# A change to a kernel

A Trainium2 kernel in raw Bass for eight cores. Each change is traced through the code before it is run; then its result is given, and at the end why.

## The inputs

From the reference program:

~~~python
kernel_name = 'mk_seq_postln_d2_jaxref_r8_812db2'
~~~

The reference program's inputs, by name, type and shape, before any split over the cores:

~~~text
L0_attn_x: float32 [4, 512, 512]
L0_attn_wq: float32 [512, 4096]
L0_attn_wk: float32 [512, 1024]
L0_attn_wv: float32 [512, 1024]
L0_attn_wo: float32 [4096, 512]
L0_ffn_w12: float32 [1024, 512]
L0_ffn_b12: float32 [1024]
L0_ffn_w3: float32 [512, 512]
L0_ffn_b3: float32 [512]
L1_attn_w_attn: float32 [512, 1536]
L1_attn_b_attn: float32 [1536]
L1_attn_w_proj: float32 [512, 512]
L1_attn_b_proj: float32 [512]
L1_ffn_w12: float32 [1024, 512]
L1_ffn_b12: float32 [1024]
L1_ffn_w3: float32 [512, 512]
L1_ffn_b3: float32 [512]
~~~

## The kernel

This version passes the check below. Parts that the changes do not touch are left out, as marked.

~~~python
import numpy as np
import concourse.bass as bass
from concourse import mybir
from contextlib import ExitStack
P = 128
CORES = 8
BATCH, SEQ, HID = 4, 512, 512
SHARE = CORES // BATCH
TT = SEQ // P
HC = HID // P
GROUPS, QH, HD = 8, 4, 128
L0_SCALE = float(HD) ** -0.5
# ... lines 13 to 27 left out
for _g in range(2, GROUPS):
# ... lines 29 to 33 left out
SLOPES = ((2.0 ** (-2.0 ** (-(np.log2(H1) - 3)))) ** np.arange(1, H1 + 1, dtype=np.float32)).astype(np.float32)
# ... lines 35 to 37 left out
def build(nc, x, xT, weights, b12, b12_rows, battn, bias_rows, rope, mask0, rel, ident, headscale, out):
# ... lines 39 to 41 left out
    with ctx:
        def sb(name, shape, dt=f32):
            return ctx.enter_context(nc.sbuf_tensor(name, shape, dt))
        def sem(name):
            return ctx.enter_context(nc.semaphore(name))
# ... lines 47 to 60 left out
        work = sb("work", [P, 5, 512])
# ... lines 62 to 83 left out
        cos_t, sin_t = tables[:, 0:SEQ], tables[:, SEQ:2 * SEQ]
        mask_t = tables[:, 2 * SEQ:3 * SEQ].rearrange("p (a k) -> p a k", a=2)
        bv_row, q_raw = tables[:, 0:HID], tables[:, HID:HID + OWN]
        work_all = work[:, :, :].rearrange("p a k -> p (a k)")
# ... lines 88 to 99 left out
        bank = [ctx.enter_context(nc.psum_tensor(f"bank{i}", [P, 512], f32)) for i in range(8)]
        A, S, T, O = bank[0:2], bank[2:4], bank[4:6], bank[6:8]
        SC, PJ = bank[0:3], bank[3]
        s_ident = sem("identity_loaded")
        s_rope = sem("rotary_and_mask_loaded")
        s_const = sem("constants_loaded")
        s_rel = sem("distances_loaded")
        s_hb = sem("halved_bias_ready")
        s_x = sem("x_loaded")
        s_xraw = [sem(f"x_transposed_loaded{c}") for c in range(HC)]
        s_x0_h = sem("x_transposed_high_done")
        s_x0 = sem("x_transposed_ready")
        s_stage = [sem(f"stage_full{i}") for i in range(2)]
        s_high = sem("weights_high_done")
        s_high0 = sem("first_weights_high_done")
        s_split = [sem(f"weights_split{i}") for i in range(2)]
        s_bias = sem("bias_row_loaded")
        s_bv = sem("value_bias_row_loaded")
        s_biased = sem("residual_biased")
        s_store = sem("out_stored")
        s_ln = sem("layernorm_done")
        s_tr = sem("xT_bank_full")
# ... lines 122 to 136 stand in the diff
        s_q = sem("q_ready")
        s_vT = sem("vT_copied")
        s_v_h = sem("v_high_done")
        s_v = sem("v_ready")
        s_masked = sem("scores_masked")
        s_exp = sem("exp_done")
        s_recip = sem("reciprocals_ready")
        s_p = sem("probs_ready")
        s_pT_h = sem("pT_high_done")
        s_pT = sem("pT_ready")
        s_aT_h = sem("aT_high_done")
        s_aT = sem("aT_ready")
        s_wo_last = sem("last_out_bank_full")
        s_whole = sem("last_out_added")
        s_up = sem("ffn_up_bank_full")
        s_tanh = sem("ffn_tanh_done")
        s_g = sem("gated_done")
        s_g_h = sem("gated_high_done")
        s_gT = sem("gated_ready")
        s_down = sem("ffn_down_bank_full")
        s_added = sem("ffn_down_added")
# ... lines 158 to 191 left out
        c_dve = sem("vector_chain")
        s_seen = {e: sem(f"wait_passed_{e}") for e in ("dve", "pool")}
        N_ROPE, N_CONST = 3, 3
        LAST = GROUPS - 1
# ... lines 196 to 205 left out
        def after(eng, s, count):
            if count > 0:
                eng.wait_ge(s, count)
# ... lines 209 to 240 left out
        def _(sp):
            def load_half(name, i):
                m = LOAD_NO[name]
                cols = LOADS[m][2] // 2
                after(sp, s_split[i], m)
# ... lines 246 to 249 left out
            def load_bias(k, used):
                after(sp, s_biased, used)
                sp.dma_start(bias_t[:, :], bias_rows[k]).then_inc(s_bias, 16)
            def stack(c):
                def move(dst, src, r):
                    for i, part in enumerate(src):
                        to, rows = slice(PR * i, PR * (i + 1)), slice(PR * r, PR * (r + 1))
                        sp.dma_start(word(dst[to, r]), word(part[rows, :, :])).then_inc(s1_stack[c % 2][r], 16)
                k_h1, k_l1 = k1[c % 2]
                sp.wait_ge(s1_k, c + 1)
                after(sp, s1_s, CU * (c - 1))
                keys = k_stack[c % 2].rearrange("p r (a k) -> p r a k", a=2)
                ahead = 1 if c < 2 else PAIRS
                for r in range(ahead):
                    move(keys, (k_h1, k_l1, k_h1), r)
                sp.wait_ge(s1_q, 2 * c + 2)
                for r in range(PAIRS):
                    move(q_stack[c % 2], (q1_h, q1_h, q1_l), r)
                    if r + ahead < PAIRS:
                        move(keys, (k_h1, k_l1, k_h1), r + ahead)
# ... lines 270 to 278 left out
            for dst, src in ((cos_t, rope[0]), (sin_t, rope[1]), (mask_t, mask0)):
                sp.dma_start(dst, src).then_inc(s_rope, 16)
# ... lines 281 to 284 left out
            for dst, src in ((headscale_t[:, :, :], headscale), (battn_t[:, :], battn), (b12_t[:, :], b12)):
                sp.dma_start(dst, src).then_inc(s_const, 16)
# ... lines 287 to 290 left out
            sp.wait_ge(s_masked, 16 * GROUPS)
# ... lines 292 to 295 left out
            stack(0)
            load("proj1")
            load_bias(2, 6)
            stack(1)
            load("up1b")
            stack(2)
            load("down1")
            stack(3)
# ... lines 304 to 310 left out
        def _(pool):
            def split(name):
                m = LOAD_NO[name]
                for i in range(2):
                    key, part, src = split_parts(name, i)
                    pool.wait_ge(s_stage[i], 16 * m + 16)
                    pool.sem_inc(s_seen["pool"], 1)
                    nc.gpsimd.tensor_copy(w_h[key][:, part], src).then_inc(s_high, 1)
                    pool.wait_ge(s_high, 2 * (m - EARLY) + i + 1)
                    nc.gpsimd.tensor_tensor(w_l[key][:, part], src, word(w_h[key][:, part]), ALU.subtract) \
                        .then_inc(s_split[i], 1)
            def add_bias(k, transposed, tiles):
                pool.wait_ge(s_bias, 16 * k + 16)
                pool.wait_ge(s_tr, transposed)
                for t in tiles:
                    nc.gpsimd.tensor_tensor(xn[:, t, :], xn[:, t, :], bias_t[:, :], ALU.add).then_inc(s_biased, 1)
            def add_own_bias(i):
# ... lines 328 to 330 left out
                nc.gpsimd.tensor_tensor(xn[:, t, :], xn[:, t, :], bias_t[:, :], ALU.add).then_inc(s_biased, 1)
            for name, _, _ in LOADS[EARLY:LOAD_NO["query1"]]:
                if name[0] in "kqo" and name[-1] in "234567" and len(name) <= 3:
                    g = int(name[-1]) - 2
                    if name[0] == "k":
                        pool.wait_ge(s_a[0], 3 * g + 2)
                    elif name[0] == "q":
                        pool.wait_ge(s_a[1], 3 * g + 3)
                    else:
                        pool.wait_ge(s_o[1], 4 * g + 4)
                elif name in ("up0a", "up0b"):
                    pool.wait_ge(s_a[1], 3 * (LAST - (name == "up0a")) + 3)
                elif name == "down0":
                    pool.wait_ge(s_o[1], 4 * (LAST - 1) + 4)
                elif name == "key1":
                    pool.wait_ge(s_a[0], 3 * LAST + 2)
# ... lines 347 to 364 left out
            for i, t in enumerate(OWN_TILES):
                pool.wait_ge(s2_tr, 2 * i + 2)
                nc.gpsimd.tensor_tensor(xn[:, t, :], xn[:, t, :], bias_t[:, :], ALU.add).then_inc(s_biased, 1)
        def three(out_ap, ah, al, bh, bl, first=True, last=True, skip=False):
            nc.tensor.matmul(out_ap, ah, bh, start=first, stop=False, skip_group_check=skip)
            nc.tensor.matmul(out_ap, ah, bl, start=False, stop=False, skip_group_check=skip)
            return nc.tensor.matmul(out_ap, al, bh, start=False, stop=last, skip_group_check=skip)
        def project(out_ap, name, width, col, moving, each=None, chunks=range(HC)):
            key, off = slot_of(name)
            for c in chunks:
                if each:
                    each(c)
                a = off + c * width + col
                last = three(out_ap, w_h[key][:, a:a + P], w_l[key][:, a:a + P],
                             moving(xT_h, c), moving(xT_l, c), c == 0, c == HC - 1)
            return last
        def all_tokens(part, c):
            return part[:, c, :]
        def own_tokens(part, c):
            return part[:, c, :].rearrange("p (y a s) -> p y a s", y=2, a=4)[:, :, 0:4:3, :]
        def down(out_ap, name, lo, chunks=range(4)):
            key, _ = slot_of(name)
            for c in chunks:
                last = three(out_ap, aT_h[:, c, lo:lo + P], aT_l[:, c, lo:lo + P],
                             w_h[key][:, c * 512:(c + 1) * 512], w_l[key][:, c * 512:(c + 1) * 512],
                             c == 0, c == 3)
            return last
# ... lines 392 to 397 stand in the diff
            def weights_ready(name):
                for i in range(2):
                    pe.wait_ge(s_split[i], LOAD_NO[name] + 1)
            def transpose_x(ev):
                ln, tiles, _ = TRANSPOSES[ev]
                after(pe, s_xT, 2 * ev)
                for i, t in enumerate(tiles):
                    pe.wait_ge(s_ln, LN_DONE[ln] + i + 1)
                    for c in range(HC):
                        at = (c % 2) * 256 + i * P
                        last = nc.tensor.transpose(T[c // 2][:, at:at + P], xn[:, t, c * P:(c + 1) * P], ident_t[:, :])
                        if i == 1 and c % 2:
                            last.then_inc(s_tr, 1)
            def xT_chunk(ev):
                def each(c):
                    if c % 2 == 0:
                        pe.wait_ge(s_xT, 2 * ev + c // 2 + 1)
                return each
            def project_early(out_ap, name, width, moving, ev):
                w, _ = slot_of(name)
                for c in range(HC):
                    if c % 2 == 0:
                        pe.wait_ge(s_tr_h, 2 * ev + c // 2 + 1)
                    a = slice(c * width, c * width + P)
                    nc.tensor.matmul(out_ap, w_h[w][:, a], moving(xT_h, c), start=c == 0, stop=False)
                    nc.tensor.matmul(out_ap, w_l[w][:, a], moving(xT_h, c), start=False, stop=False)
                for c in range(HC):
                    xT_chunk(ev)(c)
                    nc.tensor.matmul(out_ap, w_h[w][:, c * width:c * width + P], moving(xT_l, c), start=False,
                                     stop=c == HC - 1)
            def l0_step(n):
                front, back = n < GROUPS, n > 0
                n1, p, pb = n - 1, n % 2, (n - 1) % 2
                def x_chunk(c):
                    pe.wait_ge(s_x0, c + 1)
                    pe.wait_ge(s_split[c // 2], 1)
                def q_chunk(c):
                    pe.wait_ge(s_split[c // 2], 2)
# ... lines 436 to 452 stand in the diff
                    pe.wait_ge(s_q, 4 * n + h + 1)
                    if h == 0:
                        pe.wait_ge(s_k, n + 1)
                    for i in range(TT):
                        if i % 2 == 0:
                            after(pe, s_s_free[i // 2], 4 * n + h)
                        lo = P if i == 0 else 0
                        k0 = (i - 1) * P + lo
                        last = three(S[i // 2][:, (i % 2) * 256 + lo:(i % 2) * 256 + 256],
                                     q_h[:, h % 2, i * P:(i + 1) * P], q_l[:, h % 2, i * P:(i + 1) * P],
                                     k_h[:, p, k0:(i + 1) * P], k_l[:, p, k0:(i + 1) * P])
                        if i % 2 == 1:
                            last.then_inc(s_s[i // 2], 1)
                def transposes(n, h):
                    if n == 0 and h == 0:
                        pe.wait_ge(s_ident, 16)
                    pe.wait_ge(s_p, 4 * n + h + 1)
                    for b in range(2):
                        after(pe, s_t_free[b], (5 * n + h + (h > 0)) if b == 0 else (4 * n + h))
                        for k, (i, j) in enumerate(T_BLOCKS[b]):
# ... lines 473 to 476 left out
                def v_transposes():
                    pe.wait_ge(s_vT, n + 1)
                    after(pe, s_t_free[0], 5 * n + 1)
                    for t in range(TT):
                        last = nc.tensor.transpose(T[0][:, t * P:(t + 1) * P], work[:, 4, t * P:(t + 1) * P],
                                                   ident_t[:, :])
                    last.then_inc(s_t[0], 1)
                def pv(n, h):
# ... lines 485 to 488 left out
                    after(pe, s_o_free[b], 4 * n + h // 2)
# ... lines 490 to 493 left out
                                     pT_h[:, h % 2, seg], pT_l[:, h % 2, seg], j == 0, j == 3, skip=True)
                    last.then_inc(s_o[b], 1)
                def wo_tile(t):
                    b = t % 2
                    if t == 0:
                        weights_ready(f"o{n1}")
                        pe.wait_ge(s_aT, 4 * n1 + 3)
                    after(pe, s_o_free[b], 4 * n1 + 2 + t // 2)
                    if t == 0:
                        down(O[b][:, :], f"o{n1}", 0, range(3))
                        pe.wait_ge(s_aT, 4 * n1 + 4)
                        down(O[b][:, :], f"o{n1}", 0, (3,)).then_inc(s_o[b], 1)
                    else:
                        down(O[b][:, :], f"o{n1}", t * P).then_inc(s_o[b], 1)
                def wo_last(t, chunks):
                    for c in chunks:
                        if t == 0:
                            pe.wait_ge(s_aT, 4 * n1 + c + 1)
                        last = down(bank[t][:, :], f"o{n1}", t * P, (c,))
                    if chunks[-1] == HC - 1:
                        last.then_inc(s_wo_last, 1)
# ... lines 515 to 529 stand in the diff
                    q(n, 0)
                if back:
                    transposes(n1, 3)
                    if not front:
                        wo_chunk(0)
                    pv(n1, 2)
                if front and n != 1:
                    v(n)
                if front:
                    q(n, 1)
                if back:
                    if not front:
                        wo_chunk(1)
                    pv(n1, 3)
                if front:
                    scores(0)
                    q(n, 2)
                if back and not front:
                    wo_chunk(2)
                    wo_chunk(3)
                    for t in HALF_TILES[1]:
                        wo_last(t, range(QH))
                elif back:
                    wo_tile(0)
                if front:
                    scores(1)
                    if not back:
                        q(n, 3)
                    transposes(n, 0)
                    if not back:
                        k(1)
                if back and front:
                    wo_tile(1)
                if front:
                    if back:
                        q(n, 3)
                    v_transposes()
                    scores(2)
                    if not back:
                        q(1, 0)
                if back and front:
                    wo_tile(2)
                if front:
                    transposes(n, 1)
                if back and n < LAST:
                    wo_tile(3)
                if front:
# ... lines 577 to 579 left out
                if front:
                    pv(n, 0)
                    if not back:
                        v(1)
                    transposes(n, 2)
            def ffn_up(f, ms):
# ... lines 586 to 588 left out
                for m in ms:
# ... lines 590 to 592 left out
                    after(pe, s_g, 4 * (f - 1) + m + 1)
# ... lines 594 to 598 left out
            def ffn_down(f, chunks):
# ... lines 600 to 602 left out
                after(pe, s_added, f)
# ... lines 604 to 627 left out
            def l1_keys(c, chunks):
                if chunks[0] == 0:
                    pe.wait_ge(s1_qraw, c)
                    after(pe, s1_aT, c - 2)
# ... lines 632 to 645 left out
            def l1_scores(u):
# ... lines 647 to 652 left out
                after(pe, s1_masked, u - 2)
# ... lines 654 to 658 left out
            def l1_transposes(u):
                pe.wait_ge(s1_exp, u + 1)
                after(pe, s1_pT[u % 2], u // 2)
# ... lines 662 to 667 left out
            def l1_pv(u):
# ... lines 669 to 672 left out
                if g == 0 or u == group_end(g - 1):
                    after(pe, s1_nat, g - 1)
# ... lines 675 to 722 left out
            def own_up(i, half, parts=(0, 1)):
# ... lines 724 to 728 left out
                after(pe, s2_add, (half + 1) * i)
# ... lines 730 to 759 left out
            for n in range(GROUPS + 1):
# ... lines 761 to 814 left out
            own_up(0, 1, (1,))
            own_up(1, 0)
            own_gated_transposes(0, 0)
            own_gated_transposes(0, 1)
            own_up(1, 1)
            own_down(0, range(2))
            own_gated_transposes(1, 0)
            own_down(0, range(2, HC))
            own_gated_transposes(1, 1)
            own_down(1, range(HC))
        @block.scalar
        def _(act):
            def copy(dst, src):
                return nc.scalar.activation(dst, src, ACT.Copy)
            def transpose_x(ev):
                lo = TRANSPOSES[ev][2]
                for b in range(2):
                    act.wait_ge(s_tr, 2 * ev + b + 1)
                    copy(xT_h[:, 2 * b:2 * b + 2, lo:lo + 256], T[b][:, :].rearrange("p (c s) -> p c s", c=2)) \
                        .then_inc(s_tr_h, 1)
# ... lines 835 to 858 stand in the diff
                        act.wait_ge(s_masked, 16 * n + 4 * h + i + 1)
                        col = (h % 2) * 4 + i
                        nc.scalar.activation(probs[:, h % 2, i, lo:256], probs[:, h % 2, i, lo:256], ACT.Exp,
                                             bias=negmax[:, col:col + 1], scale=-1.0,
                                             accum_out=sums[:, col:col + 1]).then_inc(s_exp, 1)
                def scale_probs(h):
                    act.wait_ge(s_recip, 4 * n + h + 1)
                    c0 = (h % 2) * 4
                    for i in range(TT):
                        pr = probs[:, h % 2, i, P if i == 0 else 0:256]
                        last = nc.scalar.activation(pr, pr, ACT.Copy, scale=recips[:, c0 + i:c0 + i + 1])
                    last.then_inc(s_p, 1)
                def pT_high(n, h):
                    for b in range(2):
                        act.wait_ge(s_t[b], (5 * n + 1 + h + (h > 0)) if b == 0 else (4 * n + h + 1))
                        w = len(T_BLOCKS[b]) * P
                        copy(pT_h[:, h % 2, b * 512:b * 512 + w], T[b][:, 0:w]).then_inc(s_pT_h, 1)
                def v_high():
                    act.wait_ge(s_t[0], 5 * n + 2)
                    copy(v_hl[:, p, 0, :, :], T[0][:, :].rearrange("p (t d) -> p t d", d=P)).then_inc(s_v_h, 1)
                def aT_high(n, h):
# ... lines 880 to 892 stand in the diff
                if back:
# ... lines 894 to 923 stand in the diff
                act.wait_ge(s_up, 4 * f + m + 1)
                after(act, s_g, 4 * f + m - 1)
                nc.scalar.activation(work[:, m % 2, 0:256], bank[m][:, 0:256], ACT.Tanh, scale=0.5,
                                     bias=hb12_t[:, m:m + 1]).then_inc(s_tanh, 1)
            def gated_high(f, m):
                lo = FFNS[f][1]
                act.wait_ge(s_g, 4 * f + m + 1)
                copy(aT_h[:, m, lo:lo + 256], work[:, 2 + m % 2, 0:256]).then_inc(s_g_h, 1)
            def gather_own(i):
                act.wait_ge(s_tr, 2 * (2 + i) + 2)
                t = OWN_TILES[i]
                copy(xn[64:P, t, :], xn[64:P, t + 1, :]).then_inc(s1_own, 1)
            def l1_k_high(c):
                for r in range(PAIRS):
                    after(act, s1_stack[c % 2][r], 96 * (c // 2))
                act.wait_ge(s1_kproj, c + 1)
                nc.scalar.activation(k1[c % 2][0], K_BANK[c][:, :].rearrange("p (a k) -> p a k", a=2), ACT.Identity,
                                     bias=battn_t[:, CH + c:CH + c + 1]).then_inc(s1_kh, 1)
            def l1_q_raw(c):
                act.wait_ge(s1_qproj, c + 1)
                after(act, s1_q, 2 * c)
                nc.scalar.activation(q_raw, Q_BANK1[c][:, 0:OWN], ACT.Identity,
                                     bias=battn_t[:, c:c + 1]).then_inc(s1_qraw, 1)
            def l1_q_high(c):
                for r in range(PAIRS):
                    after(act, s1_stack[(c - 1) % 2][r], 96 * ((c + 1) // 2))
# ... lines 950 to 961 left out
            def l1_pT(u):
                act.wait_ge(s1_t, u + 1)
                after(act, s1_pv, u - 2)
                copy(pT1[:, u % 3, :], T[0][:, :]).then_inc(s1_pT[0], 1)
            def l1_aT_high(c):
                act.wait_ge(s1_natT, c + 1)
                copy(aT_h[:, c, 0:OWN], PJ[:, OWN:2 * OWN]).then_inc(s1_aT_h, 1)
            def l1_last_aT_high(i):
                act.wait_ge(s1_natT, CH + i)
                copy(aT_h[:, CH - 1, i * P:(i + 1) * P], LAST_OUT_BANK[i][:, 0:P]).then_inc(s1_aT_h, 1)
            def own_xT_high(i):
                for b in range(2):
                    act.wait_ge(s2_tr, 2 * i + b + 1)
                    copy(xT_h[:, 2 * b:2 * b + 2, i * P:(i + 1) * P],
# ... lines 976 to 980 left out
            def own_gated_high(i, half):
                act.wait_ge(s2_gtr, 2 * i + half + 1)
                copy(aT_h[:, 2 * half:2 * half + 2, i * P:(i + 1) * P],
                     GT_BANK[i][half][:, 0:256].rearrange("p (c s) -> p c s", c=2)).then_inc(s2_g_h, 1)
            def first_weights_high(name, i):
                key, part, src = split_parts(name, i)
                act.wait_ge(s_stage[i], 16 * LOAD_NO[name] + 16)
                copy(w_h[key][:, part], src).then_inc(s_high0, 1)
            def x_high(c):
                act.wait_ge(s_xraw[c], 16)
                copy(xT_h[:, c, :], x_raw[:, c, :]).then_inc(s_x0_h, 1)
# ... lines 992 to 997 left out
            for n in range(GROUPS + 1):
# ... lines 999 to 1047 left out
            own_gated_high(0, 1)
            own_tanh(1, 0)
            own_gated_high(1, 0)
            own_tanh(1, 1)
            own_gated_high(1, 1)
        @block.vector
        def _(dve):
            count = [0]
            def link(ins):
                count[0] += 1
                ins.then_inc(c_dve, 1)
                dve.wait_ge(c_dve, count[0])
            def low(dst, src, high):
                return nc.vector.tensor_tensor(dst, src, word(high), ALU.subtract)
            def transpose_x(ev):
                lo = TRANSPOSES[ev][2]
                for b in range(2):
                    dve.wait_ge(s_tr_h, 2 * ev + b + 1)
                    low(xT_l[:, 2 * b:2 * b + 2, lo:lo + 256], T[b][:, :].rearrange("p (c s) -> p c s", c=2),
                        xT_h[:, 2 * b:2 * b + 2, lo:lo + 256]).then_inc(s_xT, 1)
            def l0_step(n):
# ... lines 1069 to 1088 stand in the diff
                        q = (item - 1) % 2
                        low(q_l[:, q, :], rot, q_h[:, q, :]).then_inc(s_q, 1)
                def mask(h):
                    for i in range(TT):
                        lo = P if i == 0 else 0
                        col = (h % 2) * 4 + i
                        if i % 2 == 0:
                            dve.wait_ge(s_s[i // 2], 4 * n + h + 1)
                            dve.sem_inc(s_seen["dve"], 1)
                        nc.vector.tensor_tensor_reduce(
                            out=probs[:, h % 2, i, lo:256], in0=S[i // 2][:, (i % 2) * 256 + lo:(i % 2) * 256 + 256],
                            in1=mask_t[:, i % 2, lo:256], scale=-L0_SCALE, scalar=BIG, op0=ALU.add, op1=ALU.min,
                            accum_out=negmax[:, col:col + 1]).then_inc(s_masked, 1)
                        if i % 2 == 1:
                            dve.wait_ge(s_masked, 16 * n + 4 * h + i + 1)
                            dve.sem_inc(s_s_free[i // 2], 1)
                def invert_sums(h):
                    c0 = (h % 2) * 4
                    dve.wait_ge(s_exp, 16 * n + 4 * h + 4)
                    nc.vector.reciprocal(recips[:, c0:c0 + 4], sums[:, c0:c0 + 4]).then_inc(s_recip, 1)
                def pT_low(n, h):
# ... lines 1110 to 1115 left out
                    dve.sem_inc(s_pT, 1)
                def v_low():
                    dve.wait_ge(s_v_h, n + 1)
                    low(v_hl[:, p, 1, :, :], T[0][:, :].rearrange("p (t d) -> p t d", d=P),
                        v_hl[:, p, 0, :, :]).then_inc(s_v, 1)
                    dve.wait_ge(s_v, n + 1)
                    dve.sem_inc(s_t_free[0], 1)
                def aT_low(n, h):
                    dve.wait_ge(s_aT_h, 4 * n + h + 1)
                    low(aT_l[:, h, :], O[h % 2][:, :], aT_h[:, h, :]).then_inc(s_aT, 1)
                    dve.wait_ge(s_aT, 4 * n + h + 1)
                    dve.sem_inc(s_o_free[h % 2], 1)
                def accumulate(t):
                    if n1 == 0 and t == 0:
                        dve.wait_ge(s_x, 16)
                    if n1 == LAST:
                        dve.wait_ge(s_wo_last, t + 1)
                        nc.vector.tensor_tensor(xn[:, t, :], bank[t][:, :], xn[:, t, :], ALU.add).then_inc(s_whole, 1)
                        return
                    dve.wait_ge(s_o[t % 2], 4 * n1 + 3 + t // 2)
                    nc.vector.tensor_tensor(xn[:, t, :], O[t % 2][:, :], xn[:, t, :], ALU.add) \
# ... lines 1137 to 1145 stand in the diff
                    pT_low(n1, 3)
                if front:
                    rot_low(n, 1)
                if back:
# ... lines 1150 to 1160 stand in the diff
                    rot_low(n, 3)
                    pT_low(n, 0)
                if back:
                    accumulate(0)
                if front:
                    invert_sums(1)
                if back:
                    accumulate(1)
                if front:
                    rotate(n, 4)
                    v_low()
                    rot_low(n, 4)
                    mask(2)
                    invert_sums(2)
                else:
                    dve.wait_ge(s_whole, 2)
                    layernorm(0)
                if back:
                    accumulate(2)
                if front:
                    pT_low(n, 1)
                if back and n != LAST:
                    accumulate(3)
                if front:
                    mask(3)
# ... lines 1186 to 1189 left out
                if front:
                    invert_sums(3)
                    if n == 0:
                        rot_low(1, 0)
                    aT_low(n, 0)
                    pT_low(n, 2)
            def ln_tile_stats(k, t):
                link(nc.vector.bn_stats(stats[:, k, :], xn[:, t, :]))
                link(nc.vector.bn_aggr(meanvar[:, k, :], stats[:, k, :]))
# ... lines 1199 to 1203 left out
            def ln_rsqrt(ln, steps):
                cols = slice(ln_slot(ln, 0), ln_slot(ln, 0) + len(LN_TILES[ln]))
                var, y, z = (newton[:, k, cols] for k in range(3))
                for step in steps:
                    if step == 0:
                        link(nc.vector.tensor_scalar(var, meanvar[:, cols, 1], EPS, None, ALU.add))
                        link(nc.vector.tensor_scalar(y.bitcast(i32), var.bitcast(i32), 1, None, ALU.logical_shift_right))
                        link(nc.vector.tensor_scalar(y.bitcast(i32), y.bitcast(i32), -1.0, RSQRT_MAGIC, ALU.mult, ALU.add))
                    else:
                        link(nc.vector.tensor_tensor(z, y, y, ALU.mult))
                        link(nc.vector.scalar_tensor_tensor(z, z, -0.5, var, ALU.mult, ALU.mult))
                        link(nc.vector.scalar_tensor_tensor(y, z, 1.5, y, ALU.add, ALU.mult))
            def ln_apply(ln):
                for i, t in enumerate(LN_TILES[ln]):
                    k = ln_slot(ln, i)
                    nc.vector.tensor_scalar(xn[:, t, :], xn[:, t, :], meanvar[:, k, 0:1], newton[:, 1, k:k + 1],
                                            ALU.subtract, ALU.mult).then_inc(s_ln, 1)
# ... lines 1221 to 1224 left out
            def ffn_gate(f, m):
                e, g = work[:, m % 2, 0:256], work[:, 2 + m % 2, 0:256]
                dve.wait_ge(s_tanh, 4 * f + m + 1)
                link(nc.vector.tensor_scalar(e, e, 0.5, 0.5, ALU.mult, ALU.add))
                link(nc.vector.scalar_tensor_tensor(g, bank[m][:, 0:256], b12_t[:, m:m + 1], e, ALU.add, ALU.mult))
                nc.vector.scalar_tensor_tensor(g, bank[m][:, 256:512], b12_t[:, 4 + m:5 + m], g,
                                               ALU.add, ALU.mult).then_inc(s_g, 1)
            def gated_low(f, m):
                lo = FFNS[f][1]
                dve.wait_ge(s_g_h, 4 * f + m + 1)
                low(aT_l[:, m, lo:lo + 256], work[:, 2 + m % 2, 0:256], aT_h[:, m, lo:lo + 256]).then_inc(s_gT, 1)
            def ffn_residual(f):
                _, _, tiles = FFNS[f]
                dve.wait_ge(s_biased, 2 * f + 2)
                for i, t in enumerate(tiles):
                    dve.wait_ge(s_down, 2 * f + i + 1)
                    last = nc.vector.tensor_tensor(xn[:, t, :], O[i][:, :], xn[:, t, :], ALU.add)
                last.then_inc(s_added, 1)
                dve.wait_ge(s_added, f + 1)
            def l1_values(t):
# ... lines 1245 to 1247 left out
                nc.vector.tensor_tensor(v1[:, t, 0:HID], bank[V_BANK[t]][:, :], bv_row, ALU.add).then_inc(s1_v, 1)
            def l1_k_low(c):
                dve.wait_ge(s1_kh, c + 1)
                nc.vector.scalar_tensor_tensor(k1[c % 2][1], K_BANK[c][:, :].rearrange("p (a k) -> p a k", a=2),
                                               battn_t[:, CH + c:CH + c + 1], word(k1[c % 2][0]),
                                               ALU.add, ALU.subtract).then_inc(s1_k, 1)
            def l1_q_low(c):
                for e in range(2):
                    dve.wait_ge(s1_qh, 2 * c + e + 1)
                    nc.vector.scalar_tensor_tensor(q1_l[:, e, :], q_raw, headscale_t[:, c, e:e + 1],
                                                   word(q1_h[:, e, :]), ALU.mult, ALU.subtract).then_inc(s1_q, 1)
            def l1_mask(u):
                after(dve, s1_t, u - RING + 1)
                dve.wait_ge(s1_s, u + 1)
                dve.sem_inc(s_seen["dve"], 1)
                for H, which, cols in heads_of(u):
                    nm = (u % RING) * 2 + H % 2
                    last = nc.vector.tensor_tensor_reduce(
                        out=probs1[:, u % RING, cols], in0=SC[u % 3][:, cols],
                        in1=rel_t[:, XK:ROW] if which else rel_t[:, 0:XK],
                        scale=-slope(H), scalar=BIG, op0=ALU.add, op1=ALU.min, accum_out=negmax[:, nm:nm + 1])
                last.then_inc(s1_masked, 1)
            def l1_pT(u):
                dve.wait_ge(s1_t, u + 1)
                after(dve, s1_pv, u - 2)
                nc.vector.tensor_copy(pT1[:, u % 3, :], T[1][:, :]).then_inc(s1_pT[1], 1)
            def l1_normalise(g):
# ... lines 1275 to 1281 left out
                link(nc.vector.reciprocal(recips1[:, which, heads], sums1[:, which, heads]))
                dve.wait_ge(s1_pv, group_end(g))
                nc.vector.tensor_tensor(
                    nat[:, which, heads.start * D1:heads.stop * D1].rearrange("p w (h d) -> p w h d", d=D1),
                    O[g % 2][:, :].rearrange("p (w h d) -> p w h d", w=w, h=per)[:, :, :, 0:D1],
                    recips1[:, which, heads].unsqueeze(3).to_broadcast([P, w, per, D1]), ALU.mult).then_inc(s1_nat, 1)
# ... lines 1288 to 1294 left out
            def l1_residual(i):
# ... lines 1296 to 1298 left out
                link(nc.vector.tensor_tensor(xn[:, t, :], PROJ_BANK[i][:, :], xn[:, t, :], ALU.add))
# ... lines 1300 to 1306 left out
            def own_add(i, half):
# ... lines 1308 to 1310 left out
                nc.vector.tensor_tensor(gates[:, i, half, :], UP_BANK[half][:, :], brows[:, half, :], ALU.add) \
                    .then_inc(s2_add, 1)
            def own_gate(i, half):
                th, x1, x2 = tanhs[:, i, half, :], gates[:, i, half, 0:256], gates[:, i, half, 256:512]
                dve.wait_ge(s2_tanh, 2 * i + half + 1)
                link(nc.vector.scalar_tensor_tensor(th, th, 1.0, x1, ALU.add, ALU.mult))
                nc.vector.scalar_tensor_tensor(x1, th, 0.5, x2, ALU.mult, ALU.mult).then_inc(s2_g, 1)
            def own_gated_low(i, half):
                dve.wait_ge(s2_g_h, 2 * i + half + 1)
                dst = (slice(None), slice(2 * half, 2 * half + 2), slice(i * P, (i + 1) * P))
                low(aT_l[dst], GT_BANK[i][half][:, 0:256].rearrange("p (c s) -> p c s", c=2), aT_h[dst]).then_inc(s2_gT, 1)
            def own_residual(i):
# ... lines 1323 to 1325 left out
                link(nc.vector.tensor_tensor(xn[:, t, :], DOWN_BANK[i][:, :], xn[:, t, :], ALU.add))
                ln_tile_stats(i, t)
            def first_weights_low(name, i):
                key, part, src = split_parts(name, i)
                dve.wait_ge(s_high0, 2 * LOAD_NO[name] + i + 1)
                low(w_l[key][:, part], src, w_h[key][:, part]).then_inc(s_split[i], 1)
# ... lines 1332 to 1342 left out
            for n in range(GROUPS + 1):
                l0_step(n)
                if n == 0:
                    dve.wait_ge(s_const, 16 * N_CONST)
                    nc.vector.tensor_scalar(hb12_t[:, :], b12_t[:, :], 0.5, None, ALU.mult).then_inc(s_hb, 1)
# ... lines 1348 to 1428 left out
            ln_apply(6)
def token_order(share):
    own, other = np.arange(64) + 64 * share, np.arange(64) + 64 * (1 - share)
    local = [np.concatenate([own, other]), np.concatenate([other, own])]
    return local, np.concatenate([t * P + local[t % 2] for t in range(TT)])
def own_positions(order):
    return [np.concatenate([order[t * P:t * P + 64], order[(t + 1) * P + 64:(t + 2) * P]]) for t in (0, 2)]
def position_tables(share):
    local, order = token_order(share)
    half = HD // 2
    inv = (np.float32(10000.0) ** (-np.arange(half, dtype=np.float32) / np.float32(half))).astype(np.float32)
    ang = (inv[:, None] * order.astype(np.float32)[None, :]).astype(np.float32)
    cos, sin = np.cos(ang).astype(np.float32), np.sin(ang).astype(np.float32)
    masks = []
    for parity in range(2):
        q = local[parity][:, None]
        before = np.where(local[1 - parity][None, :] > q, 0.0, -BIG)
        same = np.where(local[parity][None, :] <= q, 0.0, -BIG)
        masks.append(np.concatenate([before, same], 1))
    rel = []
# ... lines 1449 to 1455 stand in the diff
    from concourse.bass_utils import run_bass_kernel_spmd as run
    g = {k: np.asarray(v) for k, v in inputs.items()}
    def slab(w):
        return np.ascontiguousarray(w.reshape(4, P, -1).transpose(1, 0, 2).reshape(P, -1))
    def rows(b):
        return np.ascontiguousarray(np.broadcast_to(b, (P, HID)))
    weights = {}
    gq = QH * HD
    for k in range(GROUPS):
        weights[f"q{k}"] = slab(g["L0_attn_wq"][:, k * gq:(k + 1) * gq])
        weights[f"kv{k}"] = slab(np.concatenate([g[n][:, k * HD:(k + 1) * HD] for n in ("L0_attn_wk", "L0_attn_wv")], 1))
        weights[f"o{k}"] = slab(g["L0_attn_wo"][k * gq:(k + 1) * gq])
    for n in range(LAYERS):
        w12 = g[f"L{n}_ffn_w12"].T
        for s in range(2):
            weights[f"up{n}{'ab'[s]}"] = slab(np.concatenate([w12[:, s * 256:(s + 1) * 256],
                                                              w12[:, 512 + s * 256:768 + s * 256]], 1))
        weights[f"down{n}"] = slab(g[f"L{n}_ffn_w3"].T)
    for k, name in enumerate(("query1", "key1", "value1")):
        weights[name] = slab(g["L1_attn_w_attn"][:, k * HID:(k + 1) * HID])
# ... lines 1476 to 1478 left out
    shared["b12"] = np.ascontiguousarray(g["L0_ffn_b12"].reshape(8, P).T)
    shared["b12_rows"] = np.ascontiguousarray(np.broadcast_to(
        g["L1_ffn_b12"].reshape(2, 2, 256).transpose(1, 0, 2).reshape(2 * HID), (P, 2 * HID)))
    shared["battn"] = np.ascontiguousarray(battn[:2 * HID].reshape(8, P).T)
    shared["bias_rows"] = np.stack([rows(b) for b in (g["L0_ffn_b3"], g["L1_attn_b_proj"], g["L1_ffn_b3"],
                                                      battn[2 * HID:])])
    shared["ident"] = np.eye(P, dtype=np.float32)
    row_head = np.arange(P) // D1
    shared["headscale"] = np.stack([np.stack([np.where(row_head % 2 == e, 1.0 / (D1 * SLOPES[c * HPC + row_head]), 0.0)
                                              for e in range(2)], 1) for c in range(CH)], 1).astype(np.float32)
    maps = []
    for core in range(CORES):
# ... lines 1491 to 1493 left out
        maps.append({**shared, **position_tables(share),
                     "x": np.ascontiguousarray(xb.reshape(TT, P, HID).transpose(1, 0, 2)),
                     "xT": np.ascontiguousarray(xb.T.reshape(HC, P, SEQ).transpose(1, 0, 2))})
# ... lines 1497 to 1502 left out
    whole = np.empty((BATCH, SEQ, HID), np.float32)
    for core in range(CORES):
# ... lines 1505 to 1508 left out
~~~

## The check

Each version is built for the chip and then run in the instruction-level simulator with its race detector on. The run must end, and the outputs must be finite and agree with the reference within bounds. A version can fail by a data race, a semaphore race, a deadlock, NaN or inf, wrong values, a read of memory that it has not written, or a refusal by the build. The simulator fills memory that was never written with NaN and refuses most reads of bytes that still belong to an earlier tile. The race detector takes semaphore waits and drains, with what follows from them, as order. Queue order serves between TensorE's matmuls and transposes, except in the row-tile case below; on another engine it does not order a compute instruction's write after an earlier compute instruction's read, whatever the distance. It also counts as data races, when nothing orders them, two engines on one PSUM bank and 32-partition quadrant, reads included; two matmuls from different row tiles of one tiling mode into one bank and quadrant; and two Pool instructions in which different Q7 cores both read or both write the same 16 partitions, the cores being counted from each operand's start partition. A wait on an engine's compute instruction covers its earlier compute instructions. Most reads of SBUF or PSUM bytes last written under another tensor's name are refused, padding included.

## Change 1, to the kernel above

~~~diff
--- before.py
+++ after.py
@@ -122,15 +122,12 @@
         s_tr_h = sem("xT_high_done")
         s_xT = sem("xT_ready")
         s_a = [sem(f"proj_bank_full{i}") for i in range(2)]
-        s_a_free = [sem(f"proj_bank_free{i}") for i in range(2)]
         s_s = [sem(f"score_bank_full{i}") for i in range(2)]
         s_s_free = [sem(f"score_bank_free{i}") for i in range(2)]
         s_t = [sem(f"transpose_bank_full{i}") for i in range(2)]
         s_t_free = [sem(f"transpose_bank_free{i}") for i in range(2)]
         s_o = [sem(f"out_bank_full{i}") for i in range(2)]
         s_o_free = [sem(f"out_bank_free{i}") for i in range(2)]
-        s_swap = [sem(f"swapped{i}") for i in range(2)]
-        s_swap_free = [sem(f"swapped_free{i}") for i in range(2)]
         s_rot = sem("rotated")
         s_rot_h = sem("rotated_high_done")
         s_k = sem("k_ready")
@@ -392,6 +389,8 @@
         Q_BANK = ((1, 0), (1, 1), (0, 2), (1, 2))
         def k_bank(n):
             return O[1] if n == 1 else A[0]
+        def rope_bank(n, item):
+            return k_bank(n) if item == 0 else A[Q_BANK[item - 1][0]]
         T_BLOCKS = [[(0, 0), (1, 0), (1, 1), (2, 1)], [(2, 2), (3, 2), (3, 3)]]
         @block.tensor
         def _(pe):
@@ -436,17 +435,23 @@
                 def k(n):
                     if n > 0:
                         weights_ready(f"kv{n}")
-                    if n != 1:
-                        after(pe, s_a_free[0], 3 * n)
+                    if n > 1:
+                        pe.wait_ge(s_q, 4 * n - 2)
                     project(k_bank(n)[:, :], f"kv{n}", 256, 0, all_tokens, x_chunk if n == 0 else None).then_inc(s_a[0], 1)
                 def v(n):
-                    after(pe, s_a_free[0], 3 * n + (n != 1))
+                    if n == 1:
+                        pe.wait_ge(s_q, 2)
+                    else:
+                        pe.wait_ge(s_k, n + 1)
                     project(A[0][:, :], f"kv{n}", 256, P, all_tokens).then_inc(s_a[0], 1)
                 def q(n, h):
                     if h == 0 and n > 0:
                         weights_ready(f"q{n}")
                     b, use = Q_BANK[h]
-                    after(pe, s_a_free[b], 3 * n + use)
+                    if h == 1:
+                        pe.wait_ge(s_vT, n + 1)
+                    else:
+                        after(pe, s_q, 4 * n + (0, 0, 1, 3)[h])
                     project(A[b][:, :], f"q{n}", 512, h * P, all_tokens, q_chunk if n == h == 0 else None) \
                         .then_inc(s_a[b], 1)
                 def scores(h):
@@ -515,15 +520,15 @@
                 def wo_chunk(c):
                     if c == 0:
                         weights_ready(f"o{n1}")
+                        pe.wait_ge(s_q, 4 * GROUPS)
                         for b in range(2):
-                            pe.wait_ge(s_a_free[b], 3 * GROUPS)
                             pe.wait_ge(s_s_free[b], 4 * GROUPS)
                     for t in HALF_TILES[0]:
                         wo_last(t, (c,))
                 if front and n != 1:
                     k(n)
                 if n == 1:
-                    pe.wait_ge(s_a_free[0], 3 + 1)
+                    pe.wait_ge(s_k, 2)
                 if back:
                     pv(n1, 1)
                 if front and n != 1:
@@ -835,24 +840,13 @@
             def l0_step(n):
                 front, back = n < GROUPS, n > 0
                 n1, p = n - 1, n % 2
-                def swap(n, item):
-                    b, use = (0, 0) if item == 0 else Q_BANK[item - 1]
-                    sbuf = item % 2
-                    sidx = (3 * n + item // 2) if sbuf == 0 else (2 * n + item // 2)
-                    src = k_bank(n) if item == 0 else A[b]
-                    act.wait_ge(s_a[b], 3 * n + use + 1)
-                    after(act, s_swap_free[sbuf], sidx)
-                    copy(work[0:64, sbuf, :], src[64:128, :])
-                    copy(work[64:128, sbuf, :], src[0:64, :]).then_inc(s_swap[sbuf], 1)
                 def high(n, item):
                     dst = k_h[:, n % 2, :] if item == 0 else q_h[:, (item - 1) % 2, :]
                     act.wait_ge(s_rot, 5 * n + item + 1)
-                    copy(dst, work[:, 2 + item % 2, :]).then_inc(s_rot_h, 1)
+                    copy(dst, rope_bank(n, item)[:, :]).then_inc(s_rot_h, 1)
                 def v_copy():
                     act.wait_ge(s_a[0], 3 * n + 2)
                     copy(work[:, 4, :], A[0][:, :]).then_inc(s_vT, 1)
-                    act.wait_ge(s_vT, n + 1)
-                    act.sem_inc(s_a_free[0], 1)
                 def exps(h):
                     for i in range(TT):
                         lo = P if i == 0 else 0
@@ -880,13 +874,9 @@
                     act.wait_ge(s_o[h % 2], 4 * n + h // 2 + 1)
                     copy(aT_h[:, h, :], O[h % 2][:, :]).then_inc(s_aT_h, 1)
                 if front and n != 1:
-                    swap(n, 0)
                     high(n, 0)
                 if back:
                     aT_high(n1, 1)
-                if front:
-                    swap(n, 1)
-                if back:
                     pT_high(n1, 3)
                 if front:
                     high(n, 1)
@@ -894,30 +884,25 @@
                     aT_high(n1, 2)
                 if front:
                     v_copy()
-                    swap(n, 2)
+                    high(n, 2)
                 if back:
                     aT_high(n1, 3)
                 if front:
-                    high(n, 2)
                     exps(0)
-                    swap(n, 3)
                     scale_probs(0)
                     high(n, 3)
                     pT_high(n, 0)
                     exps(1)
                     scale_probs(1)
-                    swap(n, 4)
                     v_high()
                     high(n, 4)
                     exps(2)
-                    if n == 0:
-                        swap(1, 0)
                     scale_probs(2)
                     pT_high(n, 1)
                     exps(3)
-                    scale_probs(3)
                     if n == 0:
                         high(1, 0)
+                    scale_probs(3)
                     aT_high(n, 0)
                     pT_high(n, 2)
             def ffn_tanh(f, m):
@@ -1069,20 +1054,16 @@
                 front, back = n < GROUPS, n > 0
                 n1, p = n - 1, n % 2
                 def rotate(n, item):
-                    b = 0 if item == 0 else Q_BANK[item - 1][0]
-                    sbuf = item % 2
-                    sidx = (3 * n + item // 2) if sbuf == 0 else (2 * n + item // 2)
-                    rot = work[:, 2 + item % 2, :]
-                    dve.wait_ge(s_swap[sbuf], sidx + 1)
-                    src = k_bank(n) if item == 0 else A[b]
-                    nc.vector.tensor_tensor(rot, src[:, :], cos_t, ALU.mult).then_inc(s_a_free[b], 1)
-                    link(nc.vector.tensor_tensor(work[:, sbuf, :], work[:, sbuf, :], sin_t, ALU.mult))
-                    nc.vector.tensor_tensor(rot, rot, work[:, sbuf, :], ALU.add).then_inc(s_rot, 1)
-                    dve.wait_ge(s_rot, 5 * n + item + 1)
-                    dve.sem_inc(s_swap_free[sbuf], 1)
+                    b, use = (0, 0) if item == 0 else Q_BANK[item - 1]
+                    src, cross = rope_bank(n, item), work[:, 0, :]
+                    dve.wait_ge(s_a[b], 3 * n + use + 1)
+                    nc.vector.tensor_tensor(cross[0:64, :], src[64:128, :], sin_t[64:128, :], ALU.mult)
+                    nc.vector.tensor_tensor(cross[64:128, :], src[0:64, :], sin_t[0:64, :], ALU.mult)
+                    link(nc.vector.tensor_tensor(src[:, :], src[:, :], cos_t, ALU.mult))
+                    nc.vector.tensor_tensor(src[:, :], src[:, :], cross, ALU.add).then_inc(s_rot, 1)
                 def rot_low(n, item):
                     dve.wait_ge(s_rot_h, 5 * n + item + 1)
-                    rot = work[:, 2 + item % 2, :]
+                    rot = rope_bank(n, item)[:, :]
                     if item == 0:
                         low(k_l[:, n % 2, :], rot, k_h[:, n % 2, :]).then_inc(s_k, 1)
                     else:
@@ -1137,9 +1118,10 @@
                         .then_inc(s_o_free[t % 2], 1)
                 if front and n != 1:
                     rotate(n, 0)
-                    rot_low(n, 0)
                 if back:
                     aT_low(n1, 1)
+                if front and n != 1:
+                    rot_low(n, 0)
                 if front:
                     rotate(n, 1)
                 if back:
@@ -1150,11 +1132,11 @@
                     aT_low(n1, 2)
                 if front:
                     rotate(n, 2)
+                    mask(0)
                 if back:
                     aT_low(n1, 3)
                 if front:
                     rot_low(n, 2)
-                    mask(0)
                     invert_sums(0)
                     rotate(n, 3)
                     mask(1)
@@ -1449,7 +1431,7 @@
     for q, keys in zip(own_positions(order), (XK, YK)):
         r = order[None, :keys] - q[:, None]
         rel.append(np.where(r <= 0, r, -BIG))
-    return {"rope": np.stack([np.concatenate([cos, cos]), np.concatenate([-sin, sin])]),
+    return {"rope": np.stack([np.concatenate([cos, cos]), np.concatenate([sin, -sin])]),
             "mask0": np.stack(masks, 1).astype(np.float32), "rel": np.concatenate(rel, 1).astype(np.float32)}
 def kernel(**inputs):
     import concourse.bacc as bacc
~~~

### Trace

1. The diff, hunk by hunk.
   - Semaphores: `s_a_free`, `s_swap` and `s_swap_free` are removed.
   - New `rope_bank` maps item 0 to `k_bank(n)` and other items to `A[Q_BANK[item-1][0]]`.
   - PE `k`, `v`, `q` wait on `s_q`, `s_k` and `s_vT` instead of `s_a_free`. `wo_chunk` waits on `s_q`, and step n=1 waits on `s_k` 2.
   - ACT: `swap` is gone. `high` copies from the PSUM bank. `v_copy` loses its trailing wait and increment, and calls are reordered.
   - DVE `rotate`: two half-partition products go into `work[:, 0, :]`, then cosine in place in the bank, then an add in place.
   - DVE `rot_low` reads the bank. Its item 0 moves after `aT_low(n1, 1)`, and `mask(0)` moves before `aT_low(n1, 3)`.
   - Host: the sign halves of the sine table are exchanged.

2. Sine sign. Before, rows 0:64 got `src[64:128] * (-sin)`. Now `cross[0:64] = src[64:128] * sin_t[64:128]`, and the new table holds -sin in rows 64:128. The upper half gets `src[0:64] * sin_t[0:64]`, which is +sin. Both values match the old ones.

3. Operands of `rotate`. Each `tensor_tensor` has one PSUM tensor input (`src`) and one SBUF input (`sin_t`, `cos_t`, `cross`), so the Trainium skill's limit of one PSUM tensor input on VectorE (the PSUM page) is kept. Writes to PSUM are fp32. No instruction has two SBUF tensor inputs, so different quadrants pose no hang here. The bank was written by the matmuls under the same tensor name. Legality closes.

4. Order inside `rotate`, first trip, n=0, item 0, bank A[0]:
   - `dve.wait_ge(s_a[0], 1)`.
   - I1 reads A[0] rows 64:128 and writes cross 0:64.
   - I2 reads A[0] rows 0:64 and writes cross 64:128.
   - I3 is `link(nc.vector.tensor_tensor(src[:, :], src[:, :], cos_t, ALU.mult))`, which writes all of A[0].
   - I4 reads A[0] and cross, and writes A[0].

   Are the writes of I3 ordered after the reads of I1 and I2? I1 and I2 carry no increment, and no wait or drain stands between them and I3. The wait in `link` comes after I3, so it protects I4 only. The check says that VectorE queue order does not order a write after an earlier read. The bytes overlap fully: I1 reads rows 64:128 and I3 writes them. This is an unordered read and write on the first use, and it recurs for each item of each group (40 times).

5. I4 against cross. The wait on `c_dve` for I3 covers I1 and I2, so I4's reads of cross are ordered. The next `rotate` writes cross again. Before it, a `rot_low` waits on `s_rot_h`, whose ACT copy waited on I4's `s_rot`. For n=0, rotate 0 is followed by rot_low 0 and then rotate 1, and rotate 2 follows rot_low 1. The cross buffer itself is safe there.

6. PE reuse of the banks. `Q_BANK = ((1, 0), (1, 1), (0, 2), (1, 2))`, so q heads 0, 1 and 3 use A[1], while k (except for n=1, where `k_bank` gives O[1]), v and q head 2 use A[0]. The last readers of A[1] for head 0 are ACT `high(n, 1)` and DVE `rot_low(n, 1)`, the latter raising `s_q` to 4n+1. The next PE writer is `q(n, 1)`, whose only wait is `pe.wait_ge(s_vT, n + 1)`. Does that cover `rot_low(n, 1)`? For n=0, `s_vT` 1 comes from `v_copy`, which follows `high(0, 1)` on ACT and waits on `s_a[0]` 2. High(0, 1) waits on `s_rot` 2, so I4 of item 1 is covered. PE's earlier wait is `s_k` 1, from rot_low 0. Neither implies `s_q` 1. DVE `low(q_l, A[1], q_h)` can therefore run while the matmuls of `q(0, 1)` overwrite A[1]. That is a race between engines and a bank conflict on the same quadrants, and if PE wins it also gives wrong low parts.

7. The same gap in a middle trip, n=3. PE waits for `s_vT` 4, while `rot_low(3, 1)` raises `s_q` to 13. The PE work before `q(3, 1)` asks for `pv(2, 2)` and `v(3)` with `s_k` 4. `rot_low(3, 0)` precedes rotate 1 on DVE, so 13 is not implied by `s_k` 4. The printed lines hold no other order.

8. The other heads. `q(n, 2)` writes A[0], which v held. The `s_vT` wait before `q(n, 1)` covers the copy, and `v`'s `s_k` wait covers item 0, so it closes. `q(n, 3)` waits on `s_q` 4n+3, and A[1] last held head 1, which is 4n+2, so it closes. `k(n)` for n>1 waits on 4n-2, though A[0]'s head 2 gives 4n-1. PE had already waited for 4(n-1)+3 = 4n-1 in `q(n-1, 3)`, so that closes by the earlier wait. `v(1)` asks for 2 while head 2 of group 0 is 3, but `q(1, 0)` has already waited for 4.

9. Deadlock through the moved `mask(0)`. It needs `s_s[0]` and `s_s[1]` at 4n+1. `scores(0)` needs `s_q` 4n+1 from `rot_low(n, 1)`, earlier on DVE. PE reaches `scores(0)` after `q(n, 1)` and `pv(n1, 3)`, and neither of their printed waits needs `aT_low(n1, 3)`. ACT reaches `v_copy` without needing `mask(0)`. `q(0, 3)` needs `s_q` 3, that is `rot_low(0, 3)`. DVE reaches it after `mask(1)`, whose `scores(1)` precedes `q(0, 3)` on PE. No cycle is seen. Lines 1186 to 1189 are left out, so the position of `rotate(1, 0)` is not judged.

10. `wo_chunk` waits for `s_q` 32, the last `rot_low`. All A banks are then free, v copies included.

11. Weighing. The fault met first is in `rotate(0, 0)`: the in-place cosine write to A[0] has no wait behind the two cross reads, on every schedule. The second is `q(n, 1)` overwriting A[1] without waiting on `s_q` 4n+1. Both are unordered accesses to PSUM, and no refusal by the build or hang seems to come before them. The forecast is a data race.

Verdict before the run: it fails with a data race (chance of passing: 4 in 100).

### Result

The version failed with a data race.

~~~text
RaceCondition: Single-core race (core 0)
WRITE(bank0) without proper synchronization with prior op READ(bank0) which is DVE instruction #10, but this WRITE is only synchronized with DVE instructions through #7.
Prior Instruction I-5539 : DVE TensorTensor wait:S[proj_bank_full0]>=1 out=[dt.float32@work_set:[[2560, 64], [1, 512]]] in=[dt.float32@bank0_set+32768:[[512, 64], [1, 512]], dt.float32@tables_set+98816:[[1536, 64], [1, 512]]] op=AluOpType.mult 
Current Instruction I-5541 : DVE TensorTensor out=[dt.float32@bank0_set:[[512, 128], [1, 512]]] in=[dt.float32@bank0_set:[[512, 128], [1, 512]], dt.float32@tables_set:[[1536, 128], [1, 512]]] op=AluOpType.mult  update:S[vector_chain]++1
~~~

## Trying a fix

Step 4 found this: the prior read I-5539, DVE #10, is its I1 on `bank0` rows 64:128, and the write I-5541 is its I3, synchronized only through #7. Linking I2 covers both cross reads. Step 6's missing `s_q` 4n+1 in `q(n, 1)` is mended too.

~~~diff
--- before.py
+++ after.py
@@ -451,4 +451,5 @@
                     if h == 1:
                         pe.wait_ge(s_vT, n + 1)
+                        pe.wait_ge(s_q, 4 * n + 1)
                     else:
                         after(pe, s_q, 4 * n + (0, 0, 1, 3)[h])
@@ -1059,5 +1060,5 @@
                     dve.wait_ge(s_a[b], 3 * n + use + 1)
                     nc.vector.tensor_tensor(cross[0:64, :], src[64:128, :], sin_t[64:128, :], ALU.mult)
-                    nc.vector.tensor_tensor(cross[64:128, :], src[0:64, :], sin_t[0:64, :], ALU.mult)
+                    link(nc.vector.tensor_tensor(cross[64:128, :], src[0:64, :], sin_t[0:64, :], ALU.mult))
                     link(nc.vector.tensor_tensor(src[:, :], src[:, :], cos_t, ALU.mult))
                     nc.vector.tensor_tensor(src[:, :], src[:, :], cross, ALU.add).then_inc(s_rot, 1)
~~~

The wait on I2 also covers I1, so the in-place cosine write follows both reads. `q(n, 1)` now follows `rot_low(n, 1)`, whose needs, `q(n, 0)` and `transposes(n1, 3)`, stand earlier on TensorE, so no cycle arises. `s_vT` stays, since `q(n, 2)` relies on it. The remaining risk is a hidden fault around the left-out place of `rotate(1, 0)` or in the reordered calls; the other bank reuses close when recounted. Chance of passing: 85 in 100.

The patched version passed the check.

The pass confirms that both patched orders suffice in the simulator, with no deadlock; the patched version was not run on a chip. The patch cures both faults and keeps the in-place rotation. The new `s_q` wait gives up the overlap of `q(n, 1)` with `rot_low(n, 1)`, the overlap that was the race. No run tested that hunk alone, so its need rests on the code. The forecast's doubt about `rotate(1, 0)` concerned left-out lines.

## Why change 1 failed

The deciding rule is the check's: outside TensorE, queue order does not order a compute instruction's write after an earlier compute instruction's read. Before the change `rotate` wrote its cosine product into `work`, and only read the bank, so it had no such write.

For the reported pair only the checker objects. By the hold model on the Trainium skill's page "VectorE: DVE Perf Modes", the second cross product reads PSUM from quadrant 0 after the first read it from quadrant 2. It therefore starts only when the first has finished, and the cosine write comes later still in a strict FIFO. The page states no such hold between the second product and the cosine write.

The trace in hindsight. The forecast was right, and step 4 decided it. The recounts hold: 5 items × 8 groups = 40, `s_q` 4·3+1 = 13, and 4(n-1)+3 = 4n-1.

Step 6 named a second fault, which no run reported: the detector stopped at the first one, and the patched version mends both together. The code supports step 6, because `s_vT` counts the copy out of A[0] and not the last read of A[1]. On a chip it could be a TensorE and VectorE collision if the two overlap in time.

Step 9 rested partly on left-out lines. The failing run did not settle its finding of no cycle. The patched version ran to the end with the moved `mask(0)` in place and one more wait on TensorE, which bears that finding out.

To carry over. When a DVE step is turned into an in-place PSUM update after separate reads of the same bank, check that a wait on the last of those reads stands before the in-place write; a wait after that write protects only later instructions.
